# A change to a kernel

A Trainium2 kernel in raw Bass. Each change is traced through the code before it is run; then its result is given, and at the end why.

## The inputs

From the reference program:

~~~python
kernel_name = 'mk_vit_tower_postln_d1_tok_img1024_r4_8a078d'
~~~

The reference program's inputs, by name, type and shape:

~~~text
x: float32 [16, 3, 96, 96]
L0_tok_W: float32 [768, 256]
L0_attn_ln1_g: float32 [256]
L0_attn_ln1_b: float32 [256]
L0_attn_Wqkv: float32 [256, 768]
L0_attn_bqkv: float32 [768]
L0_attn_Wo: float32 [256, 256]
L0_attn_bo: float32 [256]
L0_attn_ln2_g: float32 [256]
L0_attn_ln2_b: float32 [256]
L0_attn_W1: float32 [256, 1024]
L0_attn_b1: float32 [1024]
L0_attn_W2: float32 [1024, 256]
L0_attn_b2: float32 [256]
L0_ffn_W1: float32 [8, 256, 1024]
L0_ffn_b1: float32 [8, 1024]
L0_ffn_W2: float32 [8, 1024, 256]
L0_ffn_b2: float32 [8, 256]
L0_ffn_Wr: float32 [256, 8]
L0_ffn_br: float32 [8]
~~~

## The kernel

This version passes the check below. Parts that the changes do not touch are left out, as marked.

~~~python
from contextlib import ExitStack
import numpy as np
import concourse.bass as bass
from concourse.bass import ds
from concourse import mybir
ALU = mybir.AluOpType
ACT = mybir.ActivationFunctionType
F32 = mybir.dt.float32
BF16 = mybir.dt.bfloat16
I32 = mybir.dt.int32
AX = mybir.AxisListType.X
P = 128
IMGS, SEQ, D, H, HD = 16, 36, 256, 16, 16
TOK = IMGS * SEQ
KT = D // P
TILES = [(t, min(P, TOK - t)) for t in range(0, TOK, P)]
NT = len(TILES)
PATCH_K = 3 * 16 * 16 // P
F = 1024
FT = F // P
E = 8
PAIRS = IMGS // 2
EARLY_IMGS = 2 * P // SEQ // 2 * 2
HG = 2
HP = H // HG
PW = 2 * SEQ
VW = HG * HD
PARTS = ((0, 2 * P), (2 * P, TOK))
LATE = NT - 2
SL = 32
HALF = 64
PER = 2
CAP = PER * SL
GP = P // SL
FG = F // GP
FIXED = E * PER
SPARE = max(k + (TOK - k * CAP - k) // SL for k in range(1, E + 1) if TOK >= k * (CAP + 1))
RF = FIXED // GP
RD = -(-SPARE // GP)
NR = RF + RD
FIRST = 0
ASKED = [r for r in range(1, RF)] + [FIRST] + [r for r in range(RF, NR)]
BW = F + D
FAR = 4096.0
EXP_W = KT * F + FT * D
ROW_W = D + 2
EPS = 1e-5
NEG = -1e30
def const_layout():
    at, out = 0, {}
    for name, w in (("ident", P), ("headmask", 4), ("cos", NT * HD), ("sin", NT * HD), ("before", P), ("ones", P),
                    ("vmask", D), ("causal", 8 * SEQ), ("id64", 64), ("tokno", NT), ("tokid", 2 * NT), ("thr", E * GP * RD),
                    ("earlier", E * E), ("spareno", GP * RD * E), ("slotno", P), ("eidx", E), ("home", E),
                    ("away", E), ("roundno", RD), ("owner", FIXED), ("part", 1)):
        out[name] = (at, at + w)
        at += w
    return out, at
def shape_constants():
    lay, width = const_layout()
    c = np.zeros((P, width), np.float32)
    p = np.arange(P)
    def put(name, a):
        lo, hi = lay[name]
        c[:, lo:hi] = np.broadcast_to(a, (P,) + a.shape[1:]).reshape(P, hi - lo)
# ... lines 65 to 78 left out
    put("causal", np.tile(ca, (1, 8)))
    put("id64", (q[:, None] == np.arange(64)[None, :]).astype(np.float32))
    put("tokno", p[:, None] + P * np.arange(NT)[None, :] + 1.0)
    put("thr", np.tile(CAP + SL * np.arange(GP * RD), E)[None, :])
    put("earlier", (np.arange(E)[None, :] < np.arange(E)[:, None]).astype(np.float32).reshape(1, -1))
    put("spareno", np.repeat(np.arange(GP * RD), E)[None, :])
    put("slotno", np.arange(P)[None, :])
    put("tokid", np.stack([np.broadcast_to(p[:, None] + 1, (P, NT)), np.broadcast_to(P * np.arange(NT), (P, NT))], 2))
    put("eidx", np.arange(E)[None, :])
    put("home", CAP * np.arange(E)[None, :])
    put("away", RF * P - CAP - CAP * np.arange(E)[None, :])
    put("roundno", GP * np.arange(RD)[None, :])
    put("owner", (np.arange(FIXED) // PER)[None, :])
    put("part", np.where((p // SL != 1) & (p % SL < E), p % SL, -1)[:, None])
    return c
def tower(nc, xT_d, tokw_d, wqkv_d, wo_d, w1_d, w2_d, we_d, wr_d, rows_d, cols_d, eb_d, const_d, out_d):
    ctx = ExitStack()
    with ctx:
        def sb(name, shape, dt=F32):
            return ctx.enter_context(nc.sbuf_tensor(name, shape, dt))
        def sem(name):
            return ctx.enter_context(nc.semaphore(name))
        lay, cw = const_layout()
        const = sb("const", [P, cw])
        def cst(name):
            return const[:, lay[name][0]:lay[name][1]]
        ident = cst("ident")
        tok_dram = nc.dram_tensor("token_rows", [TOK + 1, ROW_W], F32, kind="Internal").ap()
        v_dram = nc.dram_tensor("v_scratch", [TOK, D], F32, kind="Internal").ap()
        RES = 2
        we = sb("expert_w", [P, E * EXP_W])
        early = we[:, RES * EXP_W:E * EXP_W]
        at = [0]
        def carve(n):
            at[0] += n
            assert at[0] <= (E - RES) * EXP_W
            return early[:, at[0] - n:at[0]]
# ... lines 116 to 122 left out
        at[0] = 4 * EXP_W
# ... lines 124 to 150 left out
        QTW = TOK + 32
# ... lines 152 to 159 left out
        AW = NT * P // 2
        spots = [scr[:, NT * P + b * AW:NT * P + (b + 1) * AW] for b in range(2)]
        spots += [nT[:, :, :].rearrange("p k n -> p (k n)")[:, b * AW:(b + 1) * AW] for b in range(3)]
        permb = [a.bitcast(BF16).rearrange("p (i n) -> p i n", i=NT) for a in spots]
        ez = [res[:, b, :] for b in (0, 2)]
        eout = [res[:, b, :] for b in (1, 3, 4)]
        blank = sb("blank", [1, ROW_W])
# ... lines 167 to 170 left out
        first = sb("first", [P, NT, E])
        gate = sb("gate", [P, NT])
        onehot = sb("onehot", [P, NT, E])
        onehotb = sb("onehotb", [P, NT + 1, E], BF16)
        beforeb = sb("beforeb", [P, P], BF16)
        onesb = sb("onesb", [P, P], BF16)
        cnt = sb("cnt", [P, 4, E])
        tmp = sb("tmp", [P, GP * RD * E])
        table = sb("table", [P, 1])
        meta = sb("meta", [P, GP * RD])
        metai = sb("metai", [P, GP * RD + 1], I32)
        over = sb("over", [P, NT])
        seat = sb("seat", [P, NT])
        away = sb("away", [P, NT])
        more = sb("more", [P, RD + 1])
        row = sb("row", [P, NT])
        pos = sb("pos", [P, NT])
        tokb = sb("tokb", [P, NT, 2], BF16)
        tidi = sb("tidi", [P, NR], I32)
        mx = sb("mx", [P, 2, H])
        rinv = sb("rinv", [P, 2, KT * PW])
        caus = sb("caus", [P, 8 * SEQ], BF16)
        id64 = sb("id64b", [P, 64], BF16)
        score = [ctx.enter_context(nc.psum_tensor(f"bank{b}{b + 1}", [P, 1024], F32)) for b in (0, 2)]
        bank = [score[b // 2][:, (b % 2) * 512:(b % 2 + 1) * 512] for b in range(4)]
        bank45 = ctx.enter_context(nc.psum_tensor("bank45", [P, 1024], F32))
        bank += [bank45[:, 0:512], bank45[:, 512:1024]]
        bank67 = ctx.enter_context(nc.psum_tensor("bank67", [P, 1024], F32))
# ... lines 199 to 249 left out
        bf_ready = sem("bf_ready")
        logit_mm = sem("logit_mm")
        shift_ready = sem("shift_ready")
        expl_ready = sem("expl_ready")
        onehot_ready = sem("onehot_ready")
        rank_mm = sem("rank_mm")
        stat_ready = sem("stat_ready")
        permb_ready = sem("permb_ready")
        tid_mm = sem("tid_mm")
        tid_ready = sem("tid_ready")
        pay_ready = sem("pay_ready")
        meta_ready = sem("meta_ready")
        xr_in = [sem(f"xr_in{r}") for r in range(NR)]
        perm_ready = sem("perm_ready")
        mine_ready = sem("mine_ready")
        slot_ready = sem("slot_ready")
# ... lines 266 to 269 left out
        up_slot, eh_ready, ehT_ready = ([sem(f"{name}{s}") for s in range(GP)] for name in
                                        ("up_slot", "eh_ready", "ehT_ready"))
        round_mm = sem("round_mm")
# ... lines 273 to 280 left out
            def square_times(out):
                if y.shape[1] == 1:
                    link(eng.scalar_tensor_tensor(out=out, in0=y, scalar=y, in1=vh, op0=ALU.mult, op1=ALU.mult))
                else:
                    link(eng.tensor_tensor(a, y, y, ALU.mult))
                    link(eng.tensor_tensor(out, a, vh, ALU.mult))
# ... lines 287 to 294 left out
        def rounds_in_use(eng):
            eng.wait_ge(meta_ready, 2)
            return eng.value_load(metai[0:1, GP * RD:GP * RD + 1], min_val=RF, max_val=NR)
        def w1_of(e, g, k):
            at = e * EXP_W + (g * KT + k) * FG
            return we[:, at:at + FG]
        def w2_of(e, j):
            at = e * EXP_W + KT * F + j * D
            return we[:, at:at + D]
        flat = "p k n -> p (k n)"
        spare_homes = [[w2[:, :, :].rearrange(flat)],
                       [mid[:, :, :].rearrange(flat), rows[:, 0:KT * F - NT * D]]]
        spare_homes += [[we[:, e * EXP_W:e * EXP_W + KT * F]] for e in range(2 * GP - 2)]
        def spare_w1_of(i, g, k):
            at = (g * KT + k) * FG
            for home in spare_homes[i]:
                if at < home.shape[-1]:
                    return home[:, at:at + FG]
                at -= home.shape[-1]
        def place(r, s):
            return s // PER + GP // PER * r if r < RF else (r - RF) % 2 * GP + s
        @block.sync
        def _(sp):
# ... lines 318 to 321 left out
            sp.dma_start(cols[:, :], cols_d).then_inc(const_in, 16)
            sp.dma_start(rows[:, :], rows_d.broadcast_to((P, 5 * D + NT * E))).then_inc(rows_in, 16)
            sp.dma_start(wqkv[:, :, :], wqkv_d).then_inc(wqkv_in, 16)
            sp.dma_start(wo[:, :, :], wo_d).then_inc(mlp_in, 16)
# ... lines 326 to 356 left out
            sp.dma_start(tok_dram[1 + whole * P:, :], pay[0:TOK - whole * P, whole, :]).then_inc(rows_out, 16)
            def owner(k):
                return sp.value_load(metai[0:1, k:k + 1], min_val=0, max_val=E - 1)
            def spare_up(k, e):
                i, lo = k % (2 * GP), 0
                for dst in spare_homes[i]:
                    n = dst.shape[-1]
                    sp.dma_start(dst, we_d[ds(e, 1), :, lo:lo + n].rearrange("o p c -> (o p) c"))\
                        .then_inc(spare_w1[i], 16)
                    lo += n
            def spare_down(k, e):
                at = k % (2 * GP) * EXP_W + KT * F
                sp.dma_start(we[:, at:at + FT * D], we_d[ds(e, 1), :, KT * F:EXP_W].rearrange("o p c -> (o p) c"))\
                    .then_inc(spare_w2[k % (2 * GP)], 16)
            sp.wait_ge(meta_ready, 1)
            o = [owner(k) for k in (0, 1)]
            spare_up(0, o[0])
            spare_up(1, o[1])
            o += [owner(k) for k in (2, 3)]
            sp.wait_ge(up_slot[PER - 1], 1)
            spare_up(2, o[2])
            sp.wait_ge(up_slot[GP - 1], 1)
            spare_up(3, o[3])
            o += [owner(k) for k in (4, 5)]
            sp.wait_ge(up_slot[PER - 1], 2)
            spare_up(4, o[4])
            sp.wait_ge(up_slot[GP - 1], 2)
            spare_up(5, o[5])
            o += [owner(k) for k in (6, 7)]
            sp.wait_ge(round_mm, 1)
            spare_down(0, o[0])
            spare_down(1, o[1])
            sp.wait_ge(up_slot[PER - 1], 3)
            spare_up(6, o[6])
            sp.wait_ge(up_slot[GP - 1], 3)
            spare_up(7, o[7])
            sp.wait_ge(round_mm, 2)
            spare_down(2, o[2])
            spare_down(3, o[3])
            sp.wait_ge(round_mm, 3)
            spare_down(4, o[4])
            spare_down(5, o[5])
            sp.wait_ge(round_mm, 4)
            spare_down(6, o[6])
            spare_down(7, o[7])
            n_rounds = rounds_in_use(sp)
            for r in range(RF + 2, NR):
                with sp.If(n_rounds > r):
                    for k in range(GP * (r - RF), GP * (r - RF + 1)):
                        e = owner(k)
                        if k % GP == 0:
                            sp.wait_ge(up_slot[GP - 1], r - 1)
                        spare_up(k, e)
                        if k % GP == 0:
                            sp.wait_ge(round_mm, r - 1)
                        spare_down(k, e)
        @block.tensor
        def _(pe):
            def transpose_tile(l, i):
                t0, n = TILES[i]
                b = bank[(1 if l == 2 else 5) + i % 2]
                pe.wait_ge(nrm_ready[l], i + 1)
                if i >= 2:
                    pe.wait_ge(nT_ready[l], i - 1)
                for k in range(KT):
                    last = pe.transpose(b[:, k * P:k * P + n], nrm[l][0:n, i, k * P:(k + 1) * P], ident[0:n, 0:n])
                last.then_inc(nT_mm[l], 1)
            def embed(i, k):
                t0, n = TILES[i]
                at = 0 if i < NT - 1 else HALF * (k % 2)
                step = 1 if i < NT - 1 else 2
                last = pe.matmul(bank[i][at:at + n, 0:D], xT[:, k, t0:t0 + n], tokw[:, k, :],
                                 start=(k < step), stop=(k >= PATCH_K - step))
                if k == PATCH_K - 1:
                    last.then_inc(tok_mm, 1)
# ... lines 432 to 460 left out
            def project_v(i):
                t0, n = TILES[i]
                dst = bank[6 if i == NT - 1 else 2 * (i % 2) + 1]
                for k in range(KT):
                    last = pe.matmul(dst[0:n, 0:D], nT[:, k, t0:t0 + n], wqkv[:, k, 2 * D:3 * D],
                                     start=(k == 0), stop=(k == KT - 1))
                last.then_inc(v_mm, 1)
            def turn_qk(i):
                t0, n = TILES[i]
                pe.wait_ge(rope_ready, i + 1)
                if i == 0:
                    pe.wait_ge(res_ready, NT)
                else:
                    pe.wait_ge(qT_ready, i)
                    pe.wait_ge(km_ready, i)
                for j, dst in enumerate((bank[4][:, 0:P], bank[4][:, P:2 * P], bank[7][:, 0:P], bank[4][:, 2 * P:3 * P])):
                    last = pe.transpose(dst[:, 0:n], ropec[0:n, i % 2, j * P:(j + 1) * P], ident[0:n, 0:n])
                last.then_inc(qkT_mm, 1)
# ... lines 479 to 514 left out
            def turn_probs(p):
                pe.wait_ge(prob_ready, p + 1)
                if p >= 1:
                    pe.wait_ge(pT_ready, p)
                else:
                    pe.wait_ge(nT_ready[0], NT)
                    pe.wait_ge(qT_ready, NT)
                    pe.wait_ge(km_ready, NT)
                for g in range(HP):
                    last = pe.transpose(bank45[0:HG * SEQ, g * P:(g + 1) * P],
                                        prob[:, p % 2, g * HG * SEQ:(g + 1) * HG * SEQ], ident)
                last.then_inc(pT_mm, 1)
# ... lines 527 to 546 left out
            def out_proj(i):
                t0, n = TILES[i]
                if i == 0:
                    pe.wait_ge(mlp_in, 64)
                    pe.wait_ge(dif_ready, PAIRS)
                if i == 3:
                    pe.wait_ge(pT_ready, PAIRS)
                pe.wait_ge(oT_ready, -(-(t0 + n) // (2 * SEQ)))
                for k in range(KT):
                    last = pe.matmul(bank[i][0:n, 0:D], oT[:, k, t0:t0 + n], wo[:, k, :],
                                     start=(k == 0), stop=(k == KT - 1))
                last.then_inc(wo_mm, 1)
# ... lines 559 to 593 left out
            for i, (t0, n) in enumerate(TILES):
# ... lines 595 to 608 left out
                last.then_inc(down_mm, 1)
            def logits(i):
                t0, n = TILES[i]
                pe.wait_ge(nT_ready[2], i + 1)
                for k in range(KT):
                    last = pe.matmul(bank[3][0:n, i * E:(i + 1) * E], nT[:, k, t0:t0 + n], wr[:, k, :],
                                     start=False, stop=(k == KT - 1), skip_group_check=True)
                return last
            def keep_busy(n):
                for _ in range(n):
                    pe.matmul(bank[7][:, 0:2 * P], ident, const[:, 0:2 * P], start=True, stop=True)
            transpose_tile(2, 0)
            for i in range(1, NT):
                if i == NT - 1:
                    keep_busy(1)
                transpose_tile(2, i)
                logits(i - 1)
            last = logits(NT - 1)
            last.then_inc(logit_mm, 1)
            def up_bias(r, lo=0, hi=GP):
                for s in range(lo, hi):
                    if r:
                        pe.wait_ge(eh_ready[s], r)
                    for g in range(GP):
                        pe.matmul(bank[s][g * SL:(g + 1) * SL, 0:FG], mine[:, r * P + s * SL:r * P + (s + 1) * SL],
                                  biasb[:, g * FG:(g + 1) * FG], start=True, stop=False)
            pe.wait_ge(mine_ready, 1)
            pe.wait_ge(bias_split, 3)
            up_bias(0, 0, GP - 1)
            keep_busy(1)
            pe.wait_ge(onehot_ready, 1)
            pe.wait_ge(bf_ready, 3)
            pe.matmul(bank[4][:, 0:(NT + 1) * E], beforeb[:, :], onehotb[:, :, :].rearrange("p i e -> p (i e)"),
                      start=True, stop=False, skip_group_check=True)
            for j in range(NT):
                later = NT - j
                last = pe.matmul(bank[4][:, (j + 1) * E:(NT + 1) * E].rearrange("p (i e) -> p i e", e=E), onesb[:, :],
                                 onehotb[:, j:j + 1, :].broadcast_to((P, later, E)),
                                 start=False, stop=(j == NT - 1), skip_group_check=True)
            last.then_inc(rank_mm, 1)
            keep_busy(3)
            def number(q):
                pe.wait_ge(permb_ready, q + 1)
                dst = bank[5 if q < RF else 7][:, 2 * P + q:2 * P + q + 1]
                for i, (t0, n) in enumerate(TILES):
                    for c in range(2):
                        last = pe.matmul(dst, permb[q % len(permb)][0:n, i, :], tokb[0:n, i, c:c + 1],
                                         start=(i == c == 0), stop=(i == NT - 1 and c == 1))
                last.then_inc(tid_mm, 1)
            def gather():
                for k in range(KT):
                    for i, (t0, n) in enumerate(TILES):
                        if k == 0 and i in (0, 2):
                            pe.wait_ge(perm_ready, 1 if i == 0 else 2)
                        last = pe.matmul(bank[6 + k][:, 0:P], pay[0:n, i, k * P:(k + 1) * P],
                                         perm[0:n, i, :], start=(i == 0), stop=(i == NT - 1))
                    last.then_inc(gather_mm, 1)
                    if k == 0:
                        number(0)
                        number(1)
            def turn(r):
                pe.wait_ge(xr_in[r], 16)
                if r > 1:
                    pe.wait_ge(turn_ready, r - 1)
                for k in range(KT):
                    last = pe.transpose(bank[6][:, k * P:(k + 1) * P], xr[:, r, k * P:(k + 1) * P], ident)
                last.then_inc(turn_mm, 1)
            def up(r):
                for s in range(GP):
                    e = place(r, s)
                    if r < RF:
                        pe.wait_ge(we_in[e], 16)
                    else:
                        pe.wait_ge(spare_w1[e], 16 * len(spare_homes[e]) * ((r - RF) // 2 + 1))
                    for k in range(KT):
                        for g in range(GP):
                            last = pe.matmul(bank[s][g * SL:(g + 1) * SL, 0:FG],
                                             xeT[:, r % 2, k, s * SL:(s + 1) * SL],
                                             w1_of(e, g, k) if r < RF else spare_w1_of(e, g, k),
                                             start=False, stop=(k == KT - 1))
                    last.then_inc(up_slot[s], 1)
            def down(r):
# ... lines 691 to 696 left out
                for j in range(FT):
                    for s in range(GP):
                        if j == 0:
                            if r >= RF:
                                pe.wait_ge(spare_w2[place(r, s)], 16 * ((r - RF) // 2 + 1))
                            pe.wait_ge(ehT_ready[s], r + 1)
                        last = pe.matmul(y[s * SL:(s + 1) * SL, 0:D], ehT[:, r % 2, s, j * SL:(j + 1) * SL],
                                         w2_of(place(r, s), j), start=False, stop=(j == FT - 1))
                last.then_inc(round_mm, 1)
            pe.wait_ge(shift_ready, 1)
            gather()
            up_bias(0, GP - 1)
            pe.wait_ge(gather_ready, KT)
            up(0)
            pe.wait_ge(tid_ready, 1)
# ... lines 712 to 748 left out
        def _(v):
            count = [0]
            def link(ins):
                count[0] += 1
                ins.then_inc(dve, 1)
                v.wait_ge(dve, count[0])
            def mark(ins):
                count[0] += 1
                ins.then_inc(dve, 1)
            seen = [0]
            def stats(src, i):
                n = TILES[i][1]
                seen[0] += 1
                link(v.bn_stats(bst[0:n, i, :], src[0:n, i, :]))
                v.bn_aggr(mv[0:n, i, :], bst[0:n, i, :]).then_inc(stat_ready, 1)
            def normalise(l, src, lo, hi):
                v.wait_ge(stat_ready, seen[0])
                vh, y, a, b = (nw[:, j, lo:hi] for j in range(4))
                inverse_root(v, link, vh, y, a, b, mv[:, lo:hi, 1])
                for i in range(lo, hi):
                    n = TILES[i][1]
                    v.tensor_scalar(nrm[l][0:n, i, 0:D], src[0:n, i, :], mv[0:n, i, 0:1], nw[0:n, 1, i:i + 1],
                                    ALU.subtract, ALU.mult).then_inc(nrm_ready[l], 1)
            def empty_qk(i):
                n = TILES[i][1]
                v.wait_ge(qk_mm, i + 1)
                if i == 0:
                    v.wait_ge(rows_in, 16)
                if i >= 2:
                    v.wait_ge(ropec_ready, i - 1)
                v.tensor_tensor(qk[0:n, i % 2, :], bank[2 * (i % 2)][0:n, :], rows[0:n, 0:2 * D],
                                ALU.add).then_inc(qk_ready, 1)
            def empty_v(i):
                n = TILES[i][1]
                src = bank[6 if i == NT - 1 else 2 * (i % 2) + 1]
                v.wait_ge(v_mm, i + 1)
                v.tensor_tensor(vt[0:n, i, :], src[0:n, 0:D], rows[0:n, 2 * D:3 * D],
                                ALU.add).then_inc(vt_ready, 1)
            def rotate(i):
                n = TILES[i][1]
                v.wait_ge(qk_ready, i + 1)
                if i >= 2:
                    v.wait_ge(rope_ready, i - 1)
                q4 = qk[0:n, i % 2, :].rearrange("p (h a c) -> p h a c", a=2, c=HD // 2)
                s4 = ropes[0:n, i % 2, :].rearrange("p (h a c) -> p h a c", a=2, c=HD // 2)
                sn = cst("sin")[0:n, i * HD:(i + 1) * HD].rearrange("p (o a c) -> p o a c", o=1, a=2)
                for a in range(2):
                    last = v.tensor_tensor(s4[:, :, a, :], q4[:, :, 1 - a, :],
                                           sn[:, :, a, :].broadcast_to((n, 2 * H, HD // 2)), ALU.mult)
                last.then_inc(ropes_ready, 1)
            def mask_keys(i):
                t0, n = TILES[i]
                v.wait_ge(qkT_mm, i + 1)
                src = bank[7][:, 0:n].rearrange("p (o n) -> p o n", o=1).broadcast_to((P, 4, n))
                hm = cst("headmask").rearrange("p (h o) -> p h o", o=1).broadcast_to((P, 4, n))
                v.tensor_tensor(km[:, 0, :, t0:t0 + n], src, hm, ALU.mult).then_inc(km_ready, 1)
# ... lines 805 to 825 left out
            def soft_in(p):
                v.wait_ge(score_mm, p + 1)
                if p >= 2:
                    v.wait_ge(prob_ready, p - 1)
                s4 = score[p % 2][:, :].rearrange("p (b n) -> p b n", b=2)[:, :, 0:8 * SEQ]\
                    .rearrange("p b (h k) -> p b h k", k=SEQ)
                link(v.tensor_reduce(mx[:, p % 2, :].rearrange("p (b h) -> p b h", b=2), s4, AX, ALU.max))
                v.tensor_tensor(dif[:, p % 2, :].rearrange("p (b h k) -> p b h k", b=2, k=SEQ), s4,
                                mx[:, p % 2, :].rearrange("p (b h o) -> p b h o", b=2, o=1)
                                .broadcast_to((P, 2, 8, SEQ)), ALU.subtract).then_inc(dif_ready, 1)
            def soft_out(p):
                v.wait_ge(av_mm, p + 1)
                b = bank[6 + p % 2]
                link(v.reciprocal(rinv[:, p % 2, :], b[:, KT * PW:2 * KT * PW]))
                v.tensor_tensor(oT[:, :, p * PW:(p + 1) * PW], b[:, 0:KT * PW].rearrange("p (t n) -> p t n", t=KT),
                                rinv[:, p % 2, :].rearrange("p (t n) -> p t n", t=KT), ALU.mult).then_inc(oT_ready, 1)
            def add_x2(i):
                n = TILES[i][1]
                v.wait_ge(wo_mm, i + 1)
                v.wait_ge(mid_ready, i + 1)
                v.tensor_tensor(x2[0:n, i, :], bank[i][0:n, 0:D], mid[0:n, i, :], ALU.add).then_inc(x2_ready, 1)
                v.wait_ge(x2_ready, i + 1)
                stats(x2, i)
# ... lines 849 to 879 left out
            v.tensor_copy(pay[:, :, D + 1], cst("tokno")).then_inc(pay_ready, 1)
# ... lines 881 to 908 left out
            def place_rows(lo, hi):
                v.tensor_tensor(perm[:, lo:hi, :],
                                row[:, lo:hi].rearrange("p (i o) -> p i o", o=1).broadcast_to((P, hi - lo, P)),
                                cst("slotno").rearrange("p (o n) -> p o n", o=1).broadcast_to((P, hi - lo, P)),
                                ALU.is_equal).then_inc(perm_ready, 1)
            def ask(q, where):
                if q >= len(permb):
                    v.wait_ge(tid_mm, q - len(permb) + 1)
                v.scalar_tensor_tensor(out=permb[q % len(permb)],
                                       in0=where[:, :].rearrange("p (i o) -> p i o", o=1).broadcast_to((P, NT, P)),
                                       scalar=float(-P * ASKED[q]),
                                       in1=cst("slotno").rearrange("p (o n) -> p o n", o=1).broadcast_to((P, NT, P)),
                                       op0=ALU.add, op1=ALU.is_equal).then_inc(permb_ready, 1)
            def told(lo, hi):
                v.wait_ge(tid_mm, hi)
                v.tensor_copy(tidi[:, lo:hi], bank[5 if lo < RF else 7][:, 2 * P + lo:2 * P + hi]).then_inc(tid_ready, 1)
            place_rows(0, 2)
            place_rows(2, NT)
            ask(0, row)
            ask(1, row)
            tb = tmp[:, :].rearrange("p (e j) -> p e j", e=E)
            counts = bank[4][:, NT * E:(NT + 1) * E].rearrange("p (e o) -> p e o", o=1)
            link(v.tensor_tensor(tb, counts.broadcast_to((P, E, GP * RD)), cst("thr").rearrange("p (e j) -> p e j", e=E),
                                 ALU.is_gt))
            link(v.tensor_reduce(cnt[:, 1, :], tb, AX, ALU.add))
            t8 = tmp[:, 0:E * E].rearrange("p (a b) -> p a b", a=E)
            link(v.tensor_tensor(t8, cnt[:, 1, :].rearrange("p (o e) -> p o e", o=1).broadcast_to((P, E, E)),
                                 cst("earlier").rearrange("p (a b) -> p a b", a=E), ALU.mult))
            link(v.tensor_reduce(cnt[:, 3, :], t8, AX, ALU.add))
            link(v.scalar_tensor_tensor(out=cnt[:, 0, :], in0=cnt[:, 3, :], scalar=float(SL), in1=cst("away"),
                                        op0=ALU.mult, op1=ALU.add))
            link(v.tensor_tensor(first[:, :, :], cnt[:, 0, :].rearrange("p (o e) -> p o e", o=1).broadcast_to(lgb),
                                 onehot[:, :, :], ALU.mult))
            link(v.tensor_reduce(away[:, :], first[:, :, :], AX, ALU.add))
            link(v.scalar_tensor_tensor(out=away[:, :], in0=over[:, :], scalar=1.0 / FAR, in1=away[:, :],
                                        op0=ALU.mult, op1=ALU.mult))
            link(v.tensor_tensor(pos[:, :], seat[:, :], away[:, :], ALU.add))
            told(0, 2)
            link(v.tensor_tensor(cnt[:, 2, :], cnt[:, 3, :], cnt[:, 1, :], ALU.add))
            tc = tmp[:, :].rearrange("p (c e) -> p c e", e=E)
            mark(v.tensor_tensor(tc, cnt[:, 2, :].rearrange("p (o e) -> p o e", o=1).broadcast_to((P, GP * RD, E)),
                                 cst("spareno").rearrange("p (c e) -> p c e", e=E), ALU.is_le))
            link(v.tensor_tensor(more[:, 0:RD], cnt[:, 2, E - 1:E].broadcast_to((P, RD)), cst("roundno"), ALU.is_gt))
            mark(v.tensor_reduce(meta[:, :], tc, AX, ALU.add))
            link(v.tensor_reduce(more[:, RD:RD + 1], more[:, 0:RD], AX, ALU.add))
            v.tensor_scalar(metai[:, 0:GP * RD], meta[:, :], float(E - 1), None, ALU.min).then_inc(meta_ready, 1)
            v.tensor_scalar(metai[:, GP * RD:GP * RD + 1], more[:, RD:RD + 1], float(RF), None, ALU.add)\
                .then_inc(meta_ready, 1)
            ask(2, row)
            ask(3, row)
            told(2, 4)
            v.tensor_scalar(mine[:, RF * P:NR * P].rearrange("p (s n) -> p s n", n=SL),
                            meta[:, :].rearrange("p (s o) -> p s o", o=1).broadcast_to((P, GP * RD, SL)),
                            cst("part"), None, ALU.is_equal).then_inc(slot_ready, 1)
            ask(4, pos)
            ask(5, pos)
            n_rounds = rounds_in_use(v)
            def turn_hidden(r):
                for s in range(GP):
                    v.wait_ge(eh_ready[s], r + 1)
                    if r >= 2:
                        v.wait_ge(round_mm, r - 1)
                    v.transpose(ehT[:, r % 2, s, :], eh[:, s, :]).then_inc(ehT_ready[s], 1)
            closed = [0]
            def close(ins):
                closed[0] += 1
                ins.then_inc(fin, 1)
                v.wait_ge(fin, closed[0])
# ... lines 977 to 1013 left out
        def _(a):
            def keep_tokens(i):
                n = TILES[i][1]
                a.wait_ge(tok_mm, i + 1)
                if i < NT - 1:
                    a.activation(res[0:n, i, :], bank[i][0:n, 0:D], ACT.Copy).then_inc(res_ready, 1)
                else:
                    a.activation(res[0:n, i, :], bank[i][HALF:HALF + n, 0:D], ACT.Copy).then_inc(half_ready, 1)
            def affine_T(l, i, g, b):
                t0, n = TILES[i]
                a.wait_ge(nT_mm[l], i + 1)
                for k in range(KT):
                    last = a.activation(nT[:, k, t0:t0 + n], bank[5 + i % 2][:, k * P:k * P + n], ACT.Identity,
                                        scale=cols[:, g * KT + k:g * KT + k + 1],
                                        bias=cols[:, b * KT + k:b * KT + k + 1])
                last.then_inc(nT_ready[l], 1)
            def copy_qT(i):
                t0, n = TILES[i]
                a.wait_ge(qkT_mm, i + 1)
                for h in range(4):
                    a.activation(km[:, 1, h, t0:t0 + n], bank[4][:, 2 * P:2 * P + n], ACT.Copy,
                                 scale=cst("headmask")[:, h:h + 1])
                a.activation(qT[:, :, t0:t0 + n], bank[4][:, 0:2 * P].rearrange("p (t n) -> p t n", t=KT)[:, :, 0:n],
                             ACT.Copy).then_inc(qT_ready, 1)
# ... lines 1038 to 1050 left out
            def exps(p):
                a.wait_ge(dif_ready, p + 1)
                if p >= 2:
                    a.wait_ge(pT_mm, p - 1)
                a.activation(prob[:, p % 2, :], dif[:, p % 2, :], ACT.Exp, scale=float(HD) ** -0.5)\
                    .then_inc(prob_ready, 1)
            def copy_pT(p):
                a.wait_ge(pT_mm, p + 1)
                if p >= 2:
                    a.wait_ge(av_mm, p - 1)
                a.activation(pT[0:HG * SEQ, p % 2, :, :].rearrange("p g (i n) -> p (g i) n", i=2),
                             bank45[0:HG * SEQ, :].rearrange("p (g n) -> p g n", n=64)[:, :, 0:SEQ],
                             ACT.Copy).then_inc(pT_ready, 1)
# ... lines 1064 to 1084 left out
                    .then_inc(nT_ready[2], 1)
            a.wait_ge(shift_ready, 1)
            a.activation(lg[:, :, :], lg[:, :, :], ACT.Exp).then_inc(expl_ready, 1)
            a.activation(table[:, :], cst("ones")[:, 0:1], ACT.Gelu)
            def hidden(r):
                for s in range(GP):
                    a.wait_ge(up_slot[s], r + 1)
                    if r:
                        a.wait_ge(ehT_ready[s], r)
                    a.activation(eh[:, s, :], bank[s][:, 0:FG], ACT.Gelu).then_inc(eh_ready[s], 1)
            def keep_turned(r):
                a.wait_ge(turn_mm, r)
                a.activation(xeT[:, r % 2, :, :].rearrange("p k n -> p (k n)"), bank[6][:, 0:KT * P], ACT.Copy)\
                    .then_inc(turn_ready, 1)
            for k in range(KT):
                a.wait_ge(gather_mm, k + 1)
                a.activation(xeT[:, 0, k, :], bank[6 + k][:, 0:P], ACT.Copy).then_inc(gather_ready, 1)
            hidden(0)
            n_rounds = rounds_in_use(a)
# ... lines 1104 to 1111 left out
        def _(g):
            g.memset(blank[:, :], 0.0).then_inc(blank_ready, 1)
            g.wait_ge(const_in, 32)
            g.tensor_copy(beforeb[:, :], cst("before")).then_inc(bf_ready, 1)
            g.tensor_copy(onesb[:, :], cst("ones")).then_inc(bf_ready, 1)
            g.tensor_copy(tokb[:, :, :].rearrange("p i c -> p (i c)"), cst("tokid")).then_inc(bf_ready, 1)
            g.tensor_copy(caus[:, :], cst("causal")).then_inc(mask_ready, 1)
            g.tensor_copy(id64[:, :], cst("id64")).then_inc(mask_ready, 1)
            g.memset(qT[:, :, TOK:QTW], 0.0).then_inc(qpad_ready, 1)
            count = [0]
            def link(ins):
                count[0] += 1
                ins.then_inc(pl, 1)
                g.wait_ge(pl, count[0])
            for i, (t0, n) in enumerate(TILES):
# ... lines 1127 to 1137 left out
            R = HG * SEQ
# ... lines 1139 to 1152 left out
            g.tensor_scalar(mine[:, 0:RF * P].rearrange("p (s n) -> p s n", n=SL),
                            cst("owner").rearrange("p (s o) -> p s o", o=1).broadcast_to((P, FIXED, SL)),
                            cst("part"), None, ALU.is_equal).then_inc(mine_ready, 1)
            g.wait_ge(nrm_ready[1], NT)
            g.wait_ge(x2_ready, NT)
            for i, (t0, n) in enumerate(TILES):
                link(g.tensor_tensor(res[0:n, i, :], res[0:n, i, :], x2[0:n, i, :], ALU.add))
                g.tensor_tensor(res[0:n, i, :], res[0:n, i, :], rows[0:n, 4 * D:5 * D], ALU.add).then_inc(hx_ready, 1)
            def fetch(q, told):
                r = ASKED[q]
                g.wait_ge(tid_ready, told)
                g.indirect_dma_start(xr[:, r, :], None, tok_dram, bass.IndirectOffsetOnAxis(tidi[:, q:q + 1], 0))\
                    .then_inc(xr_in[r], 16)
            g.wait_ge(rows_out, 16 * 3)
            fetch(0, 1)
            fetch(1, 1)
            fetch(2, 2)
# ... lines 1170 to 1174 left out
            def store(r):
                o = r % 3
                g.wait_ge(eout_ready, 2 * r + 2)
                g.indirect_dma_start(out_d, bass.IndirectOffsetOnAxis(eti[:, o:o + 1], 0), eout[o], None,
                                     bounds_check=TOK - 1, oob_is_err=False).then_inc(out_st[o], 16)
            for r in range(RF):
                store(r)
# ... lines 1182 to 1187 left out
def kernel(x, L0_tok_W, L0_attn_ln1_g, L0_attn_ln1_b, L0_attn_Wqkv, L0_attn_bqkv, L0_attn_Wo, L0_attn_bo,
# ... lines 1189 to 1192 left out
    def on_partitions(w):
        w = np.asarray(w)
        return w.reshape(-1, P, w.shape[-1]).transpose(1, 0, 2)
# ... lines 1196 to 1202 left out
    rows = np.concatenate([np.asarray(L0_attn_bqkv)[qkv_cols], np.asarray(L0_attn_bo), np.asarray(L0_attn_b2),
                           np.tile(np.asarray(L0_ffn_br), NT)])[None, :]
# ... lines 1205 to 1217 left out
    args = [nc.dram_tensor(k + "_in", a.shape, F32, kind="ExternalInput").ap() for k, a in arrays.items()]
    out = nc.dram_tensor("out", (TOK, D), F32, kind="ExternalOutput").ap()
# ... lines 1220 to 1223 left out
~~~

## The check

Each version is built for the chip and then run in the instruction-level simulator with its race detector on. The run must end, and the outputs must be finite and agree with the reference within bounds. A version can fail by a data race, a semaphore race, a deadlock, NaN or inf, wrong values, a read of memory that it has not written, or a refusal by the build. The simulator fills memory that was never written with NaN and refuses most reads of bytes that still belong to an earlier tile.

## Change 1, to the kernel above

~~~diff
--- before.py
+++ after.py
@@ -7,6 +7,7 @@
 ACT = mybir.ActivationFunctionType
 F32 = mybir.dt.float32
 BF16 = mybir.dt.bfloat16
+FP16 = mybir.dt.float16
 I32 = mybir.dt.int32
 AX = mybir.AxisListType.X
 P = 128
@@ -45,13 +46,15 @@
 EXP_W = KT * F + FT * D
 ROW_W = D + 2
 EPS = 1e-5
+ZEROS = 4
+ROUND = 2.0 ** 23
 NEG = -1e30
 def const_layout():
     at, out = 0, {}
     for name, w in (("ident", P), ("headmask", 4), ("cos", NT * HD), ("sin", NT * HD), ("before", P), ("ones", P),
-                    ("vmask", D), ("causal", 8 * SEQ), ("id64", 64), ("tokno", NT), ("tokid", 2 * NT), ("thr", E * GP * RD),
-                    ("earlier", E * E), ("spareno", GP * RD * E), ("slotno", P), ("eidx", E), ("home", E),
-                    ("away", E), ("roundno", RD), ("owner", FIXED), ("part", 1)):
+                    ("vmask", D), ("causal", 8 * SEQ), ("id64", 64), ("tokno", NT),
+                    ("spareno", GP * RD * E), ("slotno", P), ("eidx", E), ("home", E),
+                    ("away", E), ("owner", FIXED), ("part", 1)):
         out[name] = (at, at + w)
         at += w
     return out, at
@@ -79,15 +82,13 @@
     put("causal", np.tile(ca, (1, 8)))
     put("id64", (q[:, None] == np.arange(64)[None, :]).astype(np.float32))
     put("tokno", p[:, None] + P * np.arange(NT)[None, :] + 1.0)
-    put("thr", np.tile(CAP + SL * np.arange(GP * RD), E)[None, :])
-    put("earlier", (np.arange(E)[None, :] < np.arange(E)[:, None]).astype(np.float32).reshape(1, -1))
-    put("spareno", np.repeat(np.arange(GP * RD), E)[None, :])
+    sn = np.repeat(np.arange(GP * RD, dtype=np.float32), E).reshape(-1, E)
+    sn[:, 0] = -1.0
+    put("spareno", sn.reshape(1, -1))
     put("slotno", np.arange(P)[None, :])
-    put("tokid", np.stack([np.broadcast_to(p[:, None] + 1, (P, NT)), np.broadcast_to(P * np.arange(NT), (P, NT))], 2))
     put("eidx", np.arange(E)[None, :])
     put("home", CAP * np.arange(E)[None, :])
     put("away", RF * P - CAP - CAP * np.arange(E)[None, :])
-    put("roundno", GP * np.arange(RD)[None, :])
     put("owner", (np.arange(FIXED) // PER)[None, :])
     put("part", np.where((p // SL != 1) & (p % SL < E), p % SL, -1)[:, None])
     return c
@@ -160,7 +161,7 @@
         AW = NT * P // 2
         spots = [scr[:, NT * P + b * AW:NT * P + (b + 1) * AW] for b in range(2)]
         spots += [nT[:, :, :].rearrange("p k n -> p (k n)")[:, b * AW:(b + 1) * AW] for b in range(3)]
-        permb = [a.bitcast(BF16).rearrange("p (i n) -> p i n", i=NT) for a in spots]
+        permb = [a.bitcast(FP16).rearrange("p (i n) -> p i n", i=NT) for a in spots]
         ez = [res[:, b, :] for b in (0, 2)]
         eout = [res[:, b, :] for b in (1, 3, 4)]
         blank = sb("blank", [1, ROW_W])
@@ -174,7 +175,7 @@
         onehotb = sb("onehotb", [P, NT + 1, E], BF16)
         beforeb = sb("beforeb", [P, P], BF16)
         onesb = sb("onesb", [P, P], BF16)
-        cnt = sb("cnt", [P, 4, E])
+        cnt = sb("cnt", [P, 3, E])
         tmp = sb("tmp", [P, GP * RD * E])
         table = sb("table", [P, 1])
         meta = sb("meta", [P, GP * RD])
@@ -182,10 +183,12 @@
         over = sb("over", [P, NT])
         seat = sb("seat", [P, NT])
         away = sb("away", [P, NT])
-        more = sb("more", [P, RD + 1])
+        more = sb("more", [P, 1])
+        runs = sb("runs", [P, 2, ZEROS + E])
+        begins = runs[:, 1, ZEROS - 1:ZEROS - 1 + E]
         row = sb("row", [P, NT])
         pos = sb("pos", [P, NT])
-        tokb = sb("tokb", [P, NT, 2], BF16)
+        tokb = sb("tokb", [P, NT], FP16)
         tidi = sb("tidi", [P, NR], I32)
         mx = sb("mx", [P, 2, H])
         rinv = sb("rinv", [P, 2, KT * PW])
@@ -259,6 +262,8 @@
         tid_ready = sem("tid_ready")
         pay_ready = sem("pay_ready")
         meta_ready = sem("meta_ready")
+        count_ready = sem("count_ready")
+        spare_ready = sem("spare_ready")
         xr_in = [sem(f"xr_in{r}") for r in range(NR)]
         perm_ready = sem("perm_ready")
         mine_ready = sem("mine_ready")
@@ -302,6 +307,9 @@
             at = e * EXP_W + KT * F + j * D
             return we[:, at:at + D]
         flat = "p k n -> p (k n)"
+        def spare_w2_of(i, j):
+            at = spare_w2_at(i) + j * D
+            return we[:, at:at + D]
         spare_homes = [[w2[:, :, :].rearrange(flat)],
                        [mid[:, :, :].rearrange(flat), rows[:, 0:KT * F - NT * D]]]
         spare_homes += [[we[:, e * EXP_W:e * EXP_W + KT * F]] for e in range(2 * GP - 2)]
@@ -311,6 +319,8 @@
                 if at < home.shape[-1]:
                     return home[:, at:at + FG]
                 at -= home.shape[-1]
+        def spare_w2_at(i):
+            return i * EXP_W + (KT * F if i < 2 * GP - 2 else 0)
         def place(r, s):
             return s // PER + GP // PER * r if r < RF else (r - RF) % 2 * GP + s
         @block.sync
@@ -365,13 +375,14 @@
                         .then_inc(spare_w1[i], 16)
                     lo += n
             def spare_down(k, e):
-                at = k % (2 * GP) * EXP_W + KT * F
+                at = spare_w2_at(k % (2 * GP))
                 sp.dma_start(we[:, at:at + FT * D], we_d[ds(e, 1), :, KT * F:EXP_W].rearrange("o p c -> (o p) c"))\
                     .then_inc(spare_w2[k % (2 * GP)], 16)
             sp.wait_ge(meta_ready, 1)
-            o = [owner(k) for k in (0, 1)]
-            spare_up(0, o[0])
-            spare_up(1, o[1])
+            o = []
+            for k in (0, 1):
+                o.append(owner(k))
+                spare_up(k, o[k])
             o += [owner(k) for k in (2, 3)]
             sp.wait_ge(up_slot[PER - 1], 1)
             spare_up(2, o[2])
@@ -393,12 +404,13 @@
             sp.wait_ge(round_mm, 2)
             spare_down(2, o[2])
             spare_down(3, o[3])
+            sp.wait_ge(up_slot[PER - 1], 4)
+            spare_down(6, o[6])
+            sp.wait_ge(up_slot[GP - 1], 4)
+            spare_down(7, o[7])
             sp.wait_ge(round_mm, 3)
             spare_down(4, o[4])
             spare_down(5, o[5])
-            sp.wait_ge(round_mm, 4)
-            spare_down(6, o[6])
-            spare_down(7, o[7])
             n_rounds = rounds_in_use(sp)
             for r in range(RF + 2, NR):
                 with sp.If(n_rounds > r):
@@ -620,9 +632,11 @@
             transpose_tile(2, 0)
             for i in range(1, NT):
                 if i == NT - 1:
-                    keep_busy(1)
+                    logits(i - 1)
+                    keep_busy(2)
                 transpose_tile(2, i)
-                logits(i - 1)
+                if i < NT - 1:
+                    logits(i - 1)
             last = logits(NT - 1)
             last.then_inc(logit_mm, 1)
             def up_bias(r, lo=0, hi=GP):
@@ -635,7 +649,7 @@
             pe.wait_ge(mine_ready, 1)
             pe.wait_ge(bias_split, 3)
             up_bias(0, 0, GP - 1)
-            keep_busy(1)
+            keep_busy(2)
             pe.wait_ge(onehot_ready, 1)
             pe.wait_ge(bf_ready, 3)
             pe.matmul(bank[4][:, 0:(NT + 1) * E], beforeb[:, :], onehotb[:, :, :].rearrange("p i e -> p (i e)"),
@@ -651,9 +665,8 @@
                 pe.wait_ge(permb_ready, q + 1)
                 dst = bank[5 if q < RF else 7][:, 2 * P + q:2 * P + q + 1]
                 for i, (t0, n) in enumerate(TILES):
-                    for c in range(2):
-                        last = pe.matmul(dst, permb[q % len(permb)][0:n, i, :], tokb[0:n, i, c:c + 1],
-                                         start=(i == c == 0), stop=(i == NT - 1 and c == 1))
+                    last = pe.matmul(dst, permb[q % len(permb)][0:n, i, :], tokb[0:n, i:i + 1],
+                                     start=(i == 0), stop=(i == NT - 1))
                 last.then_inc(tid_mm, 1)
             def gather():
                 for k in range(KT):
@@ -663,9 +676,6 @@
                         last = pe.matmul(bank[6 + k][:, 0:P], pay[0:n, i, k * P:(k + 1) * P],
                                          perm[0:n, i, :], start=(i == 0), stop=(i == NT - 1))
                     last.then_inc(gather_mm, 1)
-                    if k == 0:
-                        number(0)
-                        number(1)
             def turn(r):
                 pe.wait_ge(xr_in[r], 16)
                 if r > 1:
@@ -701,10 +711,13 @@
                                 pe.wait_ge(spare_w2[place(r, s)], 16 * ((r - RF) // 2 + 1))
                             pe.wait_ge(ehT_ready[s], r + 1)
                         last = pe.matmul(y[s * SL:(s + 1) * SL, 0:D], ehT[:, r % 2, s, j * SL:(j + 1) * SL],
-                                         w2_of(place(r, s), j), start=False, stop=(j == FT - 1))
+                                         w2_of(place(r, s), j) if r < RF else spare_w2_of(place(r, s), j),
+                                         start=False, stop=(j == FT - 1))
                 last.then_inc(round_mm, 1)
             pe.wait_ge(shift_ready, 1)
             gather()
+            number(0)
+            number(1)
             up_bias(0, GP - 1)
             pe.wait_ge(gather_ready, KT)
             up(0)
@@ -926,16 +939,11 @@
             place_rows(2, NT)
             ask(0, row)
             ask(1, row)
-            tb = tmp[:, :].rearrange("p (e j) -> p e j", e=E)
-            counts = bank[4][:, NT * E:(NT + 1) * E].rearrange("p (e o) -> p e o", o=1)
-            link(v.tensor_tensor(tb, counts.broadcast_to((P, E, GP * RD)), cst("thr").rearrange("p (e j) -> p e j", e=E),
-                                 ALU.is_gt))
-            link(v.tensor_reduce(cnt[:, 1, :], tb, AX, ALU.add))
-            t8 = tmp[:, 0:E * E].rearrange("p (a b) -> p a b", a=E)
-            link(v.tensor_tensor(t8, cnt[:, 1, :].rearrange("p (o e) -> p o e", o=1).broadcast_to((P, E, E)),
-                                 cst("earlier").rearrange("p (a b) -> p a b", a=E), ALU.mult))
-            link(v.tensor_reduce(cnt[:, 3, :], t8, AX, ALU.add))
-            link(v.scalar_tensor_tensor(out=cnt[:, 0, :], in0=cnt[:, 3, :], scalar=float(SL), in1=cst("away"),
+            told(0, 2)
+            ask(2, row)
+            ask(3, row)
+            v.wait_ge(spare_ready, 1)
+            link(v.scalar_tensor_tensor(out=cnt[:, 0, :], in0=begins, scalar=float(SL), in1=cst("away"),
                                         op0=ALU.mult, op1=ALU.add))
             link(v.tensor_tensor(first[:, :, :], cnt[:, 0, :].rearrange("p (o e) -> p o e", o=1).broadcast_to(lgb),
                                  onehot[:, :, :], ALU.mult))
@@ -943,20 +951,8 @@
             link(v.scalar_tensor_tensor(out=away[:, :], in0=over[:, :], scalar=1.0 / FAR, in1=away[:, :],
                                         op0=ALU.mult, op1=ALU.mult))
             link(v.tensor_tensor(pos[:, :], seat[:, :], away[:, :], ALU.add))
-            told(0, 2)
-            link(v.tensor_tensor(cnt[:, 2, :], cnt[:, 3, :], cnt[:, 1, :], ALU.add))
-            tc = tmp[:, :].rearrange("p (c e) -> p c e", e=E)
-            mark(v.tensor_tensor(tc, cnt[:, 2, :].rearrange("p (o e) -> p o e", o=1).broadcast_to((P, GP * RD, E)),
-                                 cst("spareno").rearrange("p (c e) -> p c e", e=E), ALU.is_le))
-            link(v.tensor_tensor(more[:, 0:RD], cnt[:, 2, E - 1:E].broadcast_to((P, RD)), cst("roundno"), ALU.is_gt))
-            mark(v.tensor_reduce(meta[:, :], tc, AX, ALU.add))
-            link(v.tensor_reduce(more[:, RD:RD + 1], more[:, 0:RD], AX, ALU.add))
-            v.tensor_scalar(metai[:, 0:GP * RD], meta[:, :], float(E - 1), None, ALU.min).then_inc(meta_ready, 1)
-            v.tensor_scalar(metai[:, GP * RD:GP * RD + 1], more[:, RD:RD + 1], float(RF), None, ALU.add)\
-                .then_inc(meta_ready, 1)
-            ask(2, row)
-            ask(3, row)
             told(2, 4)
+            v.wait_ge(meta_ready, 1)
             v.tensor_scalar(mine[:, RF * P:NR * P].rearrange("p (s n) -> p s n", n=SL),
                             meta[:, :].rearrange("p (s o) -> p s o", o=1).broadcast_to((P, GP * RD, SL)),
                             cst("part"), None, ALU.is_equal).then_inc(slot_ready, 1)
@@ -1085,6 +1081,8 @@
                     .then_inc(nT_ready[2], 1)
             a.wait_ge(shift_ready, 1)
             a.activation(lg[:, :, :], lg[:, :, :], ACT.Exp).then_inc(expl_ready, 1)
+            a.wait_ge(rank_mm, 1)
+            a.activation(cnt[:, 2, :], bank[4][:, NT * E:(NT + 1) * E], ACT.Copy).then_inc(count_ready, 1)
             a.activation(table[:, :], cst("ones")[:, 0:1], ACT.Gelu)
             def hidden(r):
                 for s in range(GP):
@@ -1114,9 +1112,10 @@
             g.wait_ge(const_in, 32)
             g.tensor_copy(beforeb[:, :], cst("before")).then_inc(bf_ready, 1)
             g.tensor_copy(onesb[:, :], cst("ones")).then_inc(bf_ready, 1)
-            g.tensor_copy(tokb[:, :, :].rearrange("p i c -> p (i c)"), cst("tokid")).then_inc(bf_ready, 1)
+            g.tensor_copy(tokb[:, :], cst("tokno")).then_inc(bf_ready, 1)
             g.tensor_copy(caus[:, :], cst("causal")).then_inc(mask_ready, 1)
             g.tensor_copy(id64[:, :], cst("id64")).then_inc(mask_ready, 1)
+            g.memset(runs[:, :, :], 0.0)
             g.memset(qT[:, :, TOK:QTW], 0.0).then_inc(qpad_ready, 1)
             count = [0]
             def link(ins):
@@ -1163,6 +1162,28 @@
                 g.wait_ge(tid_ready, told)
                 g.indirect_dma_start(xr[:, r, :], None, tok_dram, bass.IndirectOffsetOnAxis(tidi[:, q:q + 1], 0))\
                     .then_inc(xr_in[r], 16)
+            tc = tmp[:, :].rearrange("p (c e) -> p c e", e=E)
+            g.wait_ge(count_ready, 1)
+            link(g.tensor_scalar(cnt[:, 1, :], cnt[:, 2, :], (SL - 1) / 2 - CAP, 1.0 / SL, ALU.add, ALU.mult))
+            link(g.tensor_scalar(cnt[:, 1, :], cnt[:, 1, :], 0.0, ROUND, ALU.max, ALU.add))
+            link(g.tensor_scalar(runs[:, 0, ZEROS:], cnt[:, 1, :], -ROUND, None, ALU.add))
+            for step, back in enumerate((1, 2, 4)):
+                old, new = runs[:, step % 2, :], runs[:, 1 - step % 2, :]
+                ins = g.tensor_tensor(new[:, ZEROS:], old[:, ZEROS:], old[:, ZEROS - back:ZEROS - back + E], ALU.add)
+                if back < 4:
+                    link(ins)
+            ins.then_inc(spare_ready, 1)
+            g.wait_ge(spare_ready, 1)
+            link(g.tensor_tensor(tc, cst("spareno").rearrange("p (c e) -> p c e", e=E),
+                                 begins.rearrange("p (o e) -> p o e", o=1).broadcast_to((P, GP * RD, E)), ALU.subtract))
+            link(g.tensor_scalar(tc, tc, 0.0, None, ALU.is_ge))
+            for w in (4, 2):
+                link(g.tensor_tensor(tc[:, :, 0:w], tc[:, :, 0:w], tc[:, :, w:2 * w], ALU.add))
+            link(g.tensor_tensor(meta[:, :].rearrange("p (c o) -> p c o", o=1), tc[:, :, 0:1], tc[:, :, 1:2], ALU.add))
+            g.tensor_copy(metai[:, 0:GP * RD], meta[:, :]).then_inc(meta_ready, 1)
+            link(g.tensor_scalar(more[:, 0:1], runs[:, 1, ZEROS + E - 1:], (GP - 1) / 2, 1.0 / GP, ALU.add, ALU.mult))
+            link(g.tensor_scalar(more[:, 0:1], more[:, 0:1], RF + ROUND, None, ALU.add))
+            g.tensor_scalar(metai[:, GP * RD:GP * RD + 1], more[:, 0:1], -ROUND, None, ALU.add).then_inc(meta_ready, 1)
             g.wait_ge(rows_out, 16 * 3)
             fetch(0, 1)
             fetch(1, 1)
~~~

### Trace

1. The hunks, in order:
 - Constants: FP16, ZEROS=4 and ROUND=2^23 are added. `thr`, `earlier`, `tokid` and `roundno` go, and column 0 of `spareno` becomes -1.
 - `permb` is viewed as FP16. `cnt` shrinks to 3 rows, `more` to 1 column; `runs` [P,2,12] and its view `begins` are new. `tokb` is one FP16 column per tile.
 - Semaphores `count_ready` and `spare_ready` are new.
 - `spare_w2_at` and `spare_w2_of` move the down weights of spare places 6 and 7; the sync queue issues them earlier.
 - PE: `logits` and `keep_busy` are reordered, `number` loses its inner loop, and `number(0/1)` follow the gather.
 - DVE: the count and meta block goes; `told(0,2)` and `ask(2/3)` move up, and waits on `spare_ready` and `meta_ready` appear.
 - ACT: it copies the counts from bank 4 to `cnt[:,2]`.
 - Pool: it clears `runs`, fills the new `tokb`, and computes spares, `meta` and `metai`.

2. Constants by hand: TOK=576, NT=5, CAP=64, SL=32, GP=4, RF=4. SPARE at k=1 is 1+511//32=16, so RD=4, NR=8 and GP*RD=16. `tmp` is [P,128], viewed as 16 by 8.

3. Does one FP16 column still number tokens exactly? `tokno` is p+128i+1, at most 640 across all five columns; FP16 holds integers to 2048. The old pair p+1 and 128i summed to the same number. `permb` holds 0 or 1 at 2 bytes, so its shape and bytes stay. Rows 0:n limit tile 4 to 64. Pool writes `tokb` before its third `bf_ready` increment, and PE waits `bf_ready` 3 before the rank matmul, ahead of `number`. Values hold.

4. Does the rounding give the old spare count? The old one counted j with count > 64+32j. The new one is (count+15.5-64)/32, then max 0, then +2^23. Count 64 gives 0.484, so 0. Count 65 gives 0.516, so 1. Count 96 gives 1.484, so 1; 97 gives 1.516, so 2. Count 0 is clamped to 0. Near 2^23 an fp32 step is 1, and the Trainium skill states that the ordinary elementwise path of this engine computes in fp32. The result is stored before -ROUND. They agree.

5. Scan: step 0 reads `runs[0]`, offset 1, and writes `runs[1]`; step 1 reads `runs[1]`, offset 2, and writes `runs[0]`; step 2 reads `runs[0]`, offset 4, columns 0..7, and writes `runs[1]` columns 4..11. That is an inclusive sum over 8. `begins` is columns 3..10 of `runs[1]`, with column 3 still zero: the exclusive sum. Steps 0 and 1 are linked and step 2 is waited through `spare_ready`.

6. Who zeroes the pad columns before the first read? `g.memset(runs[:, :, :], 0.0)` has no increment of its own. Later linked Pool instructions complete and are waited through `pl` before the scan; the Pool queue is strict FIFO per core, and every access is to a core's own partitions. The cross-core hazard of Pool needs another core's partitions, which none of these reads uses. Closed.

7. `metai`: the old value was min(7, number of e with inclusive[e] <= c). The new value counts e=1..7 with begins[e] <= c, that is inclusive[0..6] <= c, while the -1 column never counts. Both agree at 0, in the middle and at 7. The fold adds columns 4..7 to 0..3, then 2..3 to 0..1, then 0 and 1; each is linked. `more`: total 0 gives 0.375, so 4; total 1 gives 0.625, so 5; total 4 gives 1.375, so 5; total 5 gives 1.625, so 6. The old formula gives the same, so 4 to 8 rounds.

8. Are the removed DVE waits needed elsewhere? `metai` and `meta` are now written by Pool and signalled by `meta_ready` 1 and 2 in order; sync, ACT and DVE wait on those before they read. DVE reads `begins` after `spare_ready` 1, and Pool does not write `runs[1]` again. `cnt` rows 0, 1 and 2 have one writing engine each, with `count_ready` ordering ACT to Pool. Earlier uses of `tmp` lie in lines left out, if any.

9. Can a cycle form? ACT waits `rank_mm`, which needs `onehot_ready`, after ACT's own Exp. Pool waits `count_ready`, with only tower-stage waits printed ahead of it. DVE reaches `told(0,2)` after `ask(1)`; PE reaches `number(1)` after `perm_ready` 2, needing `permb_ready` 2. No back edge appears. `fetch(2,2)` needs `told(2,4)`, which needs `spare_ready` and `meta_ready`, both earlier on Pool. Closed.

10. Down weights of places 6 and 7: EXP_W=2048+2048=4096. The new addresses are 6*4096 and 7*4096, the up weights of experts 6 and 7. `place(3,s)` gives expert 6 for s=0,1 and 7 for s=2,3. `up_slot[1]>=4` follows slot 1's up of round 3, PE being in order, so slot 0's as well; `up_slot[3]>=4` covers expert 7. `spare_homes` use only experts 0..5 of `we`, so nothing overlaps. Round 7 reloads them after `round_mm` 6, that is after down(5). Up of round 3 needs `we_in`, not a spare down load. Reads go through `spare_w2_of`. Consistent.

11. PE order: i=4 runs `logits(3)`, two busy matmuls, transpose 4, then `logits(4)`; each tile is projected once. `keep_busy` writes bank 7 columns 0..255 well before the gather overwrites them with start set. `number(2)` waits `permb_ready` 3, now issued after `told(0,2)`, so bank 5 is not written under that read. `ask(2)` writes `nT`, whose last PE read precedes `logit_mm`, upstream of `rank_mm`.

12. Bank 4: ACT now reads columns 40..47 after `rank_mm`. Does DVE read ranks from bank 4 at the same moment? The consumer of columns 0..39 lies in the lines left out before `place_rows`, so its order against ACT is not visible. The Trainium skill says that ACT and DVE reads of one bank and quadrant collide, reads against reads included; the printed kernel itself separates `copy_qT` (bank 4) from `mask_keys` (bank 7). No write is involved on either side, so this is no ordinary memory race. It stays the main risk. Later PE writes to bank 4 lie in `down`, and before them PE passes `gather_ready`, which ACT raises after the copy.

13. Operand legality: Pool touches only SBUF; ACT reads PSUM and writes SBUF; FP16 meets FP16 in `number`. Space shrinks with the constants.

14. Forecast: arithmetic, addresses and semaphores agree throughout. The riskiest new access is ACT's read of bank 4, ordered behind its producer by `a.wait_ge(rank_mm, 1)`; only a read-against-read conflict with an unseen DVE line could break it. A pass is expected, with moderate confidence.

Verdict before the run: it passes the check (chance of passing: 62 in 100).

### Result

The version failed with a data race.

~~~text
PsumBankConflict: PSUM bank conflict (core 0): DVE READ(bank45) and the earlier Activation READ(bank45) both use PSUM bank 4, partitions 0-31, and nothing orders them: the earlier instruction is Activation instruction #89 and engine DVE is only synchronized with Activation instructions through #88.
Prior Instruction I-3093 : ACT Activation wait:S[rank_mm]>=1 out=[dt.float32@cnt_set+16:[[24, 128], [1, 8]]] in=[dt.float32@bank45_set+40:[[1024, 128], [1, 8]], 0, 1, 0] func=ActivationFunctionType.Copy  update:S[count_ready]++1
Current Instruction I-2556 : DVE TensorTensor wait:S[rank_mm]>=1 out=[dt.float32@first_set:[[40, 128], [1, 40]]] in=[dt.float32@bank45_set:[[1024, 128], [1, 40]], dt.float32@onehot_set:[[40, 128], [1, 40]]] op=AluOpType.mult  update:S[dve]++1
~~~

## Trying a fix

Step 12 found this: ACT's copy of bank45 columns 40 to 47 and DVE's multiply of columns 0 to 39 into `first` both wait only for `rank_mm` and share bank 4. ACT must wait for `perm_ready`, which `place_rows` raises after DVE's rank arithmetic, likely through `row`.

~~~diff
--- before.py
+++ after.py
@@ -1082,5 +1082,5 @@
             a.wait_ge(shift_ready, 1)
             a.activation(lg[:, :, :], lg[:, :, :], ACT.Exp).then_inc(expl_ready, 1)
-            a.wait_ge(rank_mm, 1)
+            a.wait_ge(perm_ready, 1)
             a.activation(cnt[:, 2, :], bank[4][:, NT * E:(NT + 1) * E], ACT.Copy).then_inc(count_ready, 1)
             a.activation(table[:, :], cst("ones")[:, 0:1], ACT.Gelu)
~~~

The first `perm_ready` increment follows DVE's bank 4 read and, through it, the rank matmuls, so ACT stays ordered behind both. DVE's path to `place_rows` needs `expl_ready`, already raised, but not `count_ready`, so no cycle appears. PE passes `gather_ready` only after ACT's copy, before later bank 4 writes. Unseen lines that read bank 4, or a second fault hidden in Pool's new chain, remain the risk. Chance of passing: 85 in 100.

The patched version passed the check.

The run confirms that this wait orders the two reads; the patched version was not run on a chip. It cures the fault, with more order than needed: ACT waits for DVE's rank arithmetic and `place_rows(0, 2)`, not just its read. That gives up this overlap for the copy and for Pool's chain behind `count_ready`. The forecast stated DVE's left-out read order and its need of `expl_ready` as settled; both rest on unseen lines.

## Why change 1 failed

The Trainium skill on PSUM reports that a ScalarE read against a VectorE read in one bank and quadrant, disjoint columns included, raised `PSUM_COLLISION` on every execute measured with overlapping streams, and mostly returned wrong data. Whether these two short reads overlap on a chip was not run. Before the change DVE read the counts itself (`counts = bank[4][...]`), so one engine's queue kept the reads apart.

The trace in hindsight. Step 12 found the pair and the rule, then left it open: "so its order against ACT is not visible". Calling it "no ordinary memory race" settled nothing, since the check counts a bank conflict as a data race. Step 14 then named `a.wait_ge(rank_mm, 1)`, which orders ACT behind PE, not behind DVE's read.

The printed lines nearly decide the order by elimination. Pool cannot read PSUM, and ACT has no read of the ranks between its Exp and `hidden`. So a DVE line must read columns 0 to 39 after `rank_mm`. ACT waits on nothing from DVE between its Exp and the copy except through `rank_mm`. The copy signals only the new `count_ready`, on which the diff adds a wait to Pool alone. `spare_ready` carries that on to DVE, but its wait comes after `place_rows` and the four asks on `row`, which already need the ranks. The patched version uses the same dependence the other way round: `perm_ready` tells ACT that DVE is past its reads.

Step 9 has one false link: on DVE `told(2, 4)` stands before `v.wait_ge(meta_ready, 1)`, so by the printed lines it needs `spare_ready` but not `meta_ready`. Its conclusion is unharmed, since one dependence fewer cannot close a cycle. In step 11 the gather overwrites only columns 0 to 127 of bank 7, not all 256 that `keep_busy` writes, which is harmless too.

To carry over. When an access to a PSUM bank moves from one engine to another, list every access by a different engine, read or write, to that bank in the same 32-partition quadrants. For each pair, look for a wait, direct or through other engines, that orders one access after the other: a shared wait on the producing matmul does not order two reads against each other, and disjoint columns do not help.
